# A change to a kernel

A Trainium2 kernel in Tile for eight cores. Each change is traced through the code before it is run; then its result is given, and at the end why.

## The inputs

From the reference program:

~~~python
kernel_name = 'mk_recurrent_d1_jaxref_r4_dbd21a'
_drawn_inputs = setup_float32
def setup_float32(seed: int=0):
    np.random.seed(seed)
    _w = jnp.asarray
    def _L0_attn_setup():
        import jax, jax.numpy as jnp
        import numpy as np
        K_FACTOR = 0.5
        key = jax.random.key(0)
        k1, k2, k3, k4 = jax.random.split(key, 4)
        B, S, H, I = (1, 512, 1024, 2752)
        x = jax.random.normal(k1, (B, S, H), dtype=jnp.float32)
        w_gate = jax.random.normal(k2, (I, H), dtype=jnp.float32) * 0.02
        w_up = jax.random.normal(k3, (I, H), dtype=jnp.float32) * 0.02
        w_down = jax.random.normal(k4, (H, I), dtype=jnp.float32) * 0.02
        return {'x': x, 'w_gate': w_gate, 'w_up': w_up, 'w_down': w_down}
    _L0_attn_in = _L0_attn_setup()
    def _L0_ffn_setup():
        import jax, jax.numpy as jnp
        import numpy as np
        D = 1024
        F = 2752
        B, S = (4, 512)
        key = jax.random.key(0)
        k_x, k_g, k_u, k_d = jax.random.split(key, 4)
        scale = 0.02
        return {'x': jax.random.normal(k_x, (B, S, D), dtype=jnp.float32), 'W_gate': jax.random.normal(k_g, (F, D), dtype=jnp.float32) * scale, 'W_up': jax.random.normal(k_u, (F, D), dtype=jnp.float32) * scale, 'W_down': jax.random.normal(k_d, (D, F), dtype=jnp.float32) * scale}
    _L0_ffn_in = _L0_ffn_setup()
    _d = {'L0_attn_x': _L0_attn_in['x'], 'L0_attn_w_gate': _L0_attn_in['w_gate'], 'L0_attn_w_up': _L0_attn_in['w_up'], 'L0_attn_w_down': _L0_attn_in['w_down'], 'L0_ffn_W_gate': _L0_ffn_in['W_gate'], 'L0_ffn_W_up': _L0_ffn_in['W_up'], 'L0_ffn_W_down': _L0_ffn_in['W_down']}
    _x0 = _d['L0_attn_x']
    _d['L0_attn_x'] = jax.random.normal(jax.random.fold_in(jax.random.key(0), 1), (4, 512, 1024), dtype=_x0.dtype)
    del _x0
    return _d
def setup_float32(seed=0):
    import zlib
    import numpy as np
    out = dict(_drawn_inputs(seed))
    spreads = {}
    factors = {}
    for name, (base, spread) in spreads.items():
        noise = np.random.default_rng([zlib.crc32(name.encode()), seed]).standard_normal(out[name].shape)
        drawn = base * np.exp(spread * noise) if base else spread * noise
        out[name] = jnp.asarray(drawn.astype(out[name].dtype))
    for name, factor in factors.items():
        out[name] = (out[name] * factor).astype(out[name].dtype)
    return out
def setup_inputs():
    return {k: jnp.asarray(v).astype(jnp.bfloat16) for k, v in setup_float32(0).items()}
~~~

## The kernel

This version passes the check below.

~~~python
import concourse.bass as bass
from concourse import mybir
from concourse.masks import make_identity
F32 = mybir.dt.float32
BF = mybir.dt.bfloat16
F16 = mybir.dt.float16
U16 = mybir.dt.uint16
A = mybir.AluOpType
AF = mybir.ActivationFunctionType
E = mybir.EngineType
ALL = ("core_a", "core_b", "hbm")
D = 1024
I = 2752
W = I // 8
KEEP = I - I // 2
NB = 22
NP = NB * 128
Q = I // 4
WIN = W - 32
LAST = Q - 32
PIECES = {
    0: ((0, 64), (64, 64), (128, 64), (192, 64), (256, 88)),
    1: ((0, 128), (128, 128), (256, 88)),
}
CHUNKS = ((0, 8), (8, 8), (16, 6))
ROUNDS = ((0, 0, D), (1, 0, 512), (1, 512, 256), (1, 768, 256))
RG = [list(range(8))]
MATS = ["L0_attn_w_gate", "L0_attn_w_up", "L0_ffn_W_gate", "L0_ffn_W_up", "L0_ffn_W_down", "L0_attn_w_down"]
def input_shard_spec():
    spec = {name: (ALL, None) for name in MATS if "W_gate" not in name and "W_up" not in name}
    spec["L0_attn_x"] = (("core_a", "core_b"), "hbm", None)
    return spec
def kernel(tc, ins, outs):
    nc = tc.nc
    x = ins["L0_attn_x"]
    out = outs[0]
    SYNC = mybir.DependencyInfo(mybir.DependencyClass.Sync, mybir.DependencyReason.DATA)
    with (
        tc.sbuf_pool(name="sb", bufs=1) as sb,
        tc.psum_pool(name="ps", bufs=1) as ps,
    ):
        ident = sb.tile([128, 128], BF, name="ident")
        make_identity(nc, ident[:])
        eps = sb.tile([128, 1], F32, name="eps")
        nc.vector.memset(eps[:], 1e-5)
        uniq = sb.tile([128, 1], F32, name="uniq")
        xs = sb.tile([128, 2, D], BF, name="xs")
        xnT = sb.tile([128, 8, 256], BF, name="xnT")
        hT = sb.tile([128, NB, 256], BF, name="hT")
        hTa = sb.tile([128, NB, 256], BF, name="hTa")
        sk = sb.tile([128, 4 * NP], BF, name="sk", tag="sk", bufs=1)
        s = [sk[:, t * NP:(t + 1) * NP] for t in range(2)]
        key = [sk[:, (2 + t) * NP:(3 + t) * NP].bitcast(F16) for t in range(2)]
        kb = [key[t].bitcast(U16) for t in range(2)]
        send_a = sb.tile([128, 2 * I + 6 * D], BF, name="send_a", tag="sendA", bufs=1)
        send_d = [sb.tile([128, NB * 128], BF, name=f"send_d{i}") for i in range(2)]
        nat = {}
        slots = {}
        last_tr = {}
        def by_rank(ap):
            return ap.rearrange("p (r f) -> p r f", r=8)
        def load_rows(m, a0, a1, engines=(nc.sync,), after=None):
            if m not in nat:
                nat[m] = sb.tile([128, 12 * 256], BF, name=f"nat{m}", tag="nat", bufs=2)
            w = ins[MATS[m]]
            for b in range(4):
                eng = engines[b * len(engines) // 4]
                part = nat[m][32 * b:32 * b + 32, :]
                cols = slice(256 * b, 256 * b + 256)
                if m == 5:
                    d_ = [eng.dma_start(out=part[:, 0:4 * Q].rearrange("i (a r k) -> i a r k", a=4, r=2)[:, :, r, :],
                                        in_=w[:, W * (4 * r + b):W * (4 * r + b + 1)].rearrange("(a i) k -> i a k", i=32))
                          for r in range(2)]
                elif m == 4:
                    d_ = [eng.dma_start(out=part[:, 0:4 * Q].rearrange("i (a k) -> i a k", a=4),
                                        in_=w[:, Q * b:Q * b + Q].rearrange("(a i) k -> i a k", i=32))]
                elif m >= 2:
                    wv = w[:, :].rearrange("(b k) d -> k b d", b=4)
                    d_ = []
                    for j in range(a0, a1):
                        o = part[:, j * D:(j + 1) * D].rearrange("i (b d) -> i b d", b=4)
                        d_.append(eng.dma_start(out=o, in_=wv[bass.ds(offs[j], 32), :, cols]))
                else:
                    v = part.rearrange("i (a d) -> i a d", a=12)
                    n = min(a1, 10)
                    d_ = [eng.dma_start(out=v[:, a0:n, :], in_=w[32 * a0:32 * n, cols].rearrange("(a i) d -> i a d", i=32))]
                    if a1 == 11:
                        d_.append(eng.dma_start(out=v[:, 10, :], in_=w[WIN:W, cols]))
                if after is not None:
                    for q in d_:
                        tc.add_manual_dep(q.ins, last_tr[after].ins.name, SYNC, reason="load order")
        def send_ap(m, i):
            if m >= 4:
                k0, n = CHUNKS[i]
                return send_d[m - 4][:, k0 * 128:(k0 + n) * 128]
            if m >= 2:
                o = 2 * I + ((m - 2) * 3 + i) * D
                return send_a[:, o:o + D]
            off, w = PIECES[m][i]
            return send_a[:, m * I + off * 8:m * I + (off + w) * 8]
        def turn(m, i):
            if m == 5:
                k0, n = CHUNKS[i]
                iv = nat[m][:, 0:4 * Q].rearrange("p (a r k) -> p r a k", a=4, r=2)
                ov = send_d[1][:].rearrange("p (c r a d) -> p r a c d", r=2, a=4, d=32)
                c0, c1 = k0 // 2, min((k0 + n) // 2, 10)
                for r in range(2):
                    last_tr[m, i] = nc.vector.transpose(
                        ov[:, r, :, c0:c1, :], iv[:, r, :, 32 * c0:32 * c1].rearrange("p a (c i) -> p a c i", i=32))
                    if i == 2:
                        last_tr[m, i] = nc.vector.transpose(ov[:, r, :, 10, :], iv[:, r, :, WIN:W])
                return
            if m == 4:
                k0, n = CHUNKS[i]
                iv = nat[m][:, 0:4 * Q].rearrange("p (a k) -> p a k", a=4)
                ov = send_d[0][:].rearrange("p (c a d) -> p a c d", a=4, d=32)
                nf = n if i < 2 else n - 1
                last_tr[m, i] = nc.vector.transpose(
                    ov[:, :, k0:k0 + nf, :], iv[:, :, 32 * k0:32 * (k0 + nf)].rearrange("p a (c i) -> p a c i", i=32))
                if i == 2:
                    nc.vector.transpose(ov[:, :, 21, :], iv[:, :, LAST:Q])
                    tail = send_d[0][:, 21 * 128:22 * 128]
                    last_tr[m, i] = nc.vector.tensor_scalar(tail, tail, uniq[:], None, A.mult)
                return
            if m >= 2:
                sv = send_ap(m, i).rearrange("p (c b i) -> p b c i", c=8, b=4)
                nv = nat[m][:, i * D:(i + 1) * D].rearrange("p (b c d) -> p b c d", b=4, c=8)
                last_tr[m, i] = nc.vector.transpose(sv, nv)
                return
            off, w = PIECES[m][i]
            sv = send_ap(m, i).rearrange("p (c f) -> p c f", c=8)
            nv = nat[m][:].rearrange("p (a c d) -> p a c d", a=12, d=32)
            nfull = w // 32
            a0 = off // 32
            last_tr[m, i] = nc.vector.transpose(sv[:, :, 0:32 * nfull].rearrange("p c (a i) -> p a c i", i=32), nv[:, a0:a0 + nfull])
            if w % 32:
                last_tr[m, i] = nc.vector.transpose(sv[:, :, w - 32:w], nv[:, 10])
        def slot_tile(name):
            return sb.tile([128, 8 * D], BF, name=name, tag="slot", bufs=6)
        def width(m, i):
            return CHUNKS[i][1] * 128 if m >= 4 else D
        def send_piece(cc, k, sem):
            inc = cc.remote_dma_broadcast_einops(slots[k], send_ap(*k), remote_sem=sem, repeat="R p f -> S p R f")
            cc.wait_inc(sem, inc, acquire=[slots[k]])
        def gather(m):
            tiles = [slot_tile(f"slot{m}_{i}") for i in range(3)]
            for i in range(3):
                slots[m, i] = by_rank(tiles[i][:, 0:8 * width(m, i)])
            with tc.collective(replica_groups=RG, shared_outs=[u[:] for u in tiles], sems=3) as cc:
                for i in range(3):
                    send_piece(cc, (m, i), cc.sems[i])
        hflat = hTa[:].rearrange("p a b -> p (a b)")
        dump = [hflat[:, t * NP:(t + 1) * NP] for t in range(2)]
        cand = sb.tile([128, 1], F32, name="cand")
        cnt = sb.tile([128, 1], F32, name="cnt")
        stp = sb.tile([128, 1], F32, name="stp")
        nb = sb.tile([128, 1], F32, name="nb")
        sm = sb.tile([128, 1], F32, name="sm")
        sg1 = sb.tile([128, 1], F32, name="sg1")
        thr = sb.tile([128, 2], F32, name="thr")
        half = sb.tile([128, 1], F32, name="half")
        its = [iter(range(15)), iter(range(15))]
        def constants():
            nc.vector.memset(cand[:], 16384.0)
            nc.vector.memset(nb[:], 0.5 - 16384.0)
            nc.vector.memset(half[:], 0.5 + NP - I)
            for v in s + kb:
                nc.gpsimd.memset(v[:, 10 * 256:NP].rearrange("p (r i) -> p r i", i=32)[:, :, 0:8], 0)
            nc.vector.memset(uniq[:], 1.0)
            for b in range(4):
                nc.vector.memset(uniq[32 * b:32 * b + 16, :], 0.0)
        def search_dve():
            it = next(its[0])
            step = 8192.0 / (1 << it)
            nc.vector.tensor_scalar(dump[0], kb[0], cand[:], None, A.is_ge, A.add, accum_out=cnt[:])
            if it < 14:
                nc.vector.tensor_scalar(stp[:], cnt[:], float(KEEP), 2 * step, A.is_ge, A.mult)
                nc.vector.scalar_tensor_tensor(cand[:], stp[:], -step, cand[:], A.add, A.add)
            else:
                nc.vector.tensor_scalar(stp[:], cnt[:], float(KEEP), -1.0, A.is_ge, A.add)
                nc.vector.tensor_tensor(thr[:, 0:1], stp[:], cand[:], A.add)
        def search_act():
            it = next(its[1])
            step = 8192.0 / (1 << it)
            nc.scalar.activation(dump[1], kb[1], AF.Sign, bias=nb[:], accum_out=sm[:])
            nc.scalar.activation(sg1[:], sm[:], AF.Sign, bias=half[:])
            if it < 14:
                nc.scalar.activation(nb[:], sg1[:], AF.Identity, bias=nb[:], scale=-step)
        def search_end():
            nc.vector.tensor_scalar(stp[:], sg1[:], 0.0, -0.5, A.is_gt, A.add)
            nc.vector.tensor_tensor(thr[:, 1:2], stp[:], nb[:], A.subtract)
        st = [sb.tile([128, 2, 6], F32, name=f"st{t}") for t in range(2)]
        mv = [sb.tile([128, 2], F32, name=f"mv{t}") for t in range(2)]
        rs = [sb.tile([128, 1], F32, name=f"rs{t}") for t in range(2)]
        xn = [sb.tile([128, D], BF, name=f"xn{t}", tag="xn", bufs=2) for t in range(2)]
        def ln_stats(t):
            for j in range(2):
                nc.vector.bn_stats(st[t][:, j, :], xs[:, t, j * 512:(j + 1) * 512])
            nc.vector.bn_aggr(mv[t][:], st[t][:].rearrange("p a b -> p (a b)"))
            nc.scalar.activation(rs[t][:], mv[t][:, 1:2], AF.Sqrt, bias=eps[:])
        def ln_apply(t):
            nc.vector.reciprocal(rs[t][:], rs[t][:])
            nc.vector.tensor_scalar(xn[t][:].rearrange("p (c b d) -> p b c d", b=4, d=32),
                                    xs[:, t, :].rearrange("p (b c d) -> p b c d", b=4, d=32),
                                    mv[t][:, 0:1], rs[t][:], A.subtract, A.mult)
        def x_transposes(t):
            p = ps.tile([128, 8, 128], BF, name="tpx", tag="tp", bufs=2)
            for c in range(8):
                nc.tensor.transpose(p[:, c, :], xn[t][:, c * 128:(c + 1) * 128], ident[:])
            dst = xnT[:, :, t * 128:(t + 1) * 128]
            if t == 0:
                nc.scalar.copy(dst.bitcast(F32), p[:].bitcast(F32))
            else:
                nc.vector.tensor_copy(dst, p[:])
        def warm(n):
            p = ps.tile([128, 512], F32, name="warm", tag="mm", bufs=6)
            for i in range(n):
                nc.tensor.matmul(p[:, 0:128], lhsT=ident[:], rhs=ident[:], start=True, stop=True)
        def nop():
            pass
        def hidden(m, i, mid=nop):
            off, w = PIECES[m][i]
            sv = slots[m, i].rearrange("p r (c f) -> p r c f", c=8)
            per = 512 // w
            for r0 in range(0, 8, per):
                r1 = min(8, r0 + per)
                n = (r1 - r0) * w
                for t in range(2):
                    p = ps.tile([128, 512], F32, name="mm", tag="mm", bufs=6)
                    for c in range(8):
                        if c == 4 and r0 == 0 and t == 0:
                            mid()
                        nc.tensor.matmul(p[:, 0:n], lhsT=xnT[:, c, t * 128:(t + 1) * 128],
                                         rhs=sv[:, r0:r1, c, :], start=(c == 0), stop=(c == 7))
                    pv = p[:, 0:n].rearrange("p (r f) -> p r f", f=w)
                    nf = w // 32
                    def parts(ap):
                        v = ap.rearrange("p (c r i) -> p r c i", r=8, i=32)
                        yield v[:, r0:r1, off // 32:off // 32 + nf, :], pv[:, :, 0:32 * nf].rearrange("p r (c i) -> p r c i", i=32)
                        if w % 32:
                            yield v[:, r0:r1, 10, 8:32], pv[:, :, 32 * nf:w]
                    if m == 0:
                        for o, v in parts(s[t]):
                            nc.scalar.activation(o, v, AF.Silu)
                        for o, v in parts(key[t]):
                            nc.scalar.activation(o, v, AF.Silu)
                    else:
                        for o, v in parts(s[t]):
                            nc.vector.tensor_tensor(o, v, o, A.mult)
                    fill()
        def magnitudes(t):
            nc.vector.tensor_scalar(kb[t], kb[t], 0x7FFF, None, A.bitwise_and)
        def ffn(m, i):
            k0, n = CHUNKS[i]
            for q in range(0, n, 2):
                p = ps.tile([128, 512], F32, name="mm", tag="mm", bufs=6)
                for r in range(2):
                    for c in range(8):
                        nc.tensor.matmul(p[:, r * 256:(r + 1) * 256], lhsT=slots[m, i][:, q + r, c * 128:(c + 1) * 128],
                                         rhs=xnT[:, c, :], start=(c == 0), stop=(c == 7))
                hv = hT[:, k0 + q:k0 + q + 2, :].rearrange("p a b -> p (a b)")
                if m == 2:
                    nc.scalar.activation(hv, p[:], AF.Silu)
                else:
                    nc.vector.tensor_tensor(hv, p[:], hv, A.mult)
                fill()
        def mask(t, i):
            c = slice(i * NP // 2, (i + 1) * NP // 2)
            nc.vector.scalar_tensor_tensor(s[t][:, c], kb[t][:, c], thr[:, t:t + 1], s[t][:, c], A.is_ge, A.mult)
        def mask_transposes(t):
            for q in range(0, NB, 8):
                n = min(8, NB - q)
                p = ps.tile([128, 8, 128], BF, name="tph", tag="tp", bufs=2)
                for k in range(q, q + n):
                    nc.tensor.transpose(p[:, k - q, :], s[t][:, k * 128:(k + 1) * 128], ident[:])
                nc.scalar.copy(hTa[:, q:q + n, t * 128:(t + 1) * 128].bitcast(F32), p[:, 0:n, :].bitcast(F32))
        S0, S1 = search_dve, search_act
        def T(m, i):
            return lambda: turn(m, i)
        def M(t, i):
            return lambda: mask(t, i)
        plan = {
            (0, 0): [T(0, 3), T(0, 4)], (0, 2): [T(1, 0)], (0, 4): [T(1, 1)], (0, 6): [T(1, 2)],
            (1, 0): [S1], (1, 1): [T(2, 0)], (1, 2): [S1, S0], (1, 3): [T(2, 1)], (1, 4): [S1], (1, 5): [T(2, 2)],
            (1, 6): [S1, S0], (1, 8): [S1, S0], (1, 10): [S1, S0], (1, 11): [T(3, 0)],
            (2, 0): [S1, T(3, 1)], (2, 1): [S0], (2, 2): [S1, T(3, 2)], (2, 3): [S0], (2, 4): [S1, S0], (2, 5): [S0],
            (2, 6): [S1, S0], (2, 7): [S0], (2, 8): [S1, S0], (2, 9): [S0], (2, 10): [S1],
            (3, 0): [S1, T(4, 0)], (3, 1): [T(4, 1)], (3, 2): [S1, T(4, 2)], (3, 3): [S0], (3, 4): [S1, S0], (3, 5): [S0],
            (3, 6): [M(0, 0)], (3, 7): [T(5, 0)], (3, 8): [M(0, 1), search_end], (3, 9): [T(5, 1)], (3, 10): [T(5, 2), M(1, 0), M(1, 1)],
        }
        place = [0, 0]
        def stage(m):
            place[:] = [m, 0]
        def fill():
            for call in plan.pop(tuple(place), []):
                call()
            place[1] += 1
        with tc.manual_schedule(engines={E.PE, E.DVE, E.Activation}):
            first = [slot_tile(f"first{u}") for u in range(6)]
            for i in range(5):
                slots[0, i] = by_rank(first[i // 2][:, 4096 * (i % 2):4096 * (i % 2) + 64 * PIECES[0][i][1]])
            for i in range(3):
                slots[1, i] = by_rank(first[3 + i][:, 0:64 * PIECES[1][i][1]])
            load_rows(0, 0, 2, engines=(nc.sync, nc.scalar))
            nc.sync.dma_start(out=xs[:, 0, :], in_=x[0, 0:128, :])
            nc.scalar.dma_start(out=xs[:, 1, :], in_=x[0, 128:256, :])
            load_rows(0, 2, 6)
            with tc.collective(replica_groups=RG, shared_outs=[u[:] for u in first], sems=8) as cc:
                warm(36)
                turn(0, 0)
                send_piece(cc, (0, 0), cc.sems[0])
                load_rows(0, 6, 11, after=(0, 0))
                ln_stats(0)
                turn(0, 1)
                send_piece(cc, (0, 1), cc.sems[1])
                ln_apply(0)
                x_transposes(0)
                warm(10)
                ln_stats(1)
                turn(0, 2)
                send_piece(cc, (0, 2), cc.sems[2])
                load_rows(1, 0, 11, after=(0, 2))
                ln_apply(1)
                constants()
                stage(0)
                hidden(0, 0, lambda: x_transposes(1))
                send_piece(cc, (0, 3), cc.sems[3])
                send_piece(cc, (0, 4), cc.sems[4])
                hidden(0, 1)
                pid = nc.sync.partition_id()
                p6 = pid % 6
                offs = [32 * pid, 32 * pid + 256, nc.s_assert_within(32 * p6 - 16 * (p6 // 5) + 512, 512, LAST)]
                send_piece(cc, (1, 0), cc.sems[5])
                load_rows(2, 0, 3, after=(1, 0))
                hidden(0, 2)
                send_piece(cc, (1, 1), cc.sems[6])
                hidden(0, 3)
                send_piece(cc, (1, 2), cc.sems[7])
                load_rows(3, 0, 3, after=(1, 2))
                hidden(0, 4)
            magnitudes(1)
            magnitudes(0)
            stage(1)
            hidden(1, 0)
            hidden(1, 1)
            gather(2)
            load_rows(4, 0, 4)
            hidden(1, 2)
            stage(2)
            ffn(2, 0)
            gather(3)
            load_rows(5, 0, 4)
            ffn(2, 1)
            ffn(2, 2)
            stage(3)
            ffn(3, 0)
            gather(4)
            ffn(3, 1)
            ffn(3, 2)
            gather(5)
            assert not plan
            g = {}
            o16 = [sb.tile([128, D], BF, name=f"o16_{t}", tag="xn", bufs=2) for t in range(2)]
            ov = out[:, :, :].rearrange("a b d -> (a b) d").rearrange("(r t p) d -> t p r d", t=2, p=128)
            def down(m, h, t, cs, wn):
                p = ps.tile([128, 512], F32, name="mm", tag="mm", bufs=6)
                for k in range(NB):
                    j = k // 8
                    wv = slots[m, j].rearrange("p r (b d) -> p r b d", d=128)[:, cs // 128:(cs + wn) // 128, k - 8 * j, :]
                    nc.tensor.matmul(p[:, 0:wn], lhsT=h[:, k, t * 128:(t + 1) * 128], rhs=wv, start=(k == 0), stop=(k == NB - 1))
                return p
            def ffn_down(t, cs, wn):
                p = down(4, hT, t, cs, wn)
                g[t, cs] = sb.tile([128, 512], F32, name=f"g{t}_{cs}", tag="g", bufs=3)
                nc.scalar.activation(g[t, cs][:, 0:wn], p[:, 0:wn], AF.Silu)
            def attn_down(t, cs, wn):
                p = down(5, hTa, t, cs, wn)
                hs = slice(cs, cs + wn)
                gv = g[t, cs // 512 * 512][:, cs % 512:cs % 512 + wn]
                nc.vector.tensor_tensor(gv, p[:, 0:wn], gv, A.mult)
                nc.vector.tensor_tensor(o16[t][:, hs], gv, xs[:, t, hs], A.add)
            recvs = {}
            def ship(cc, k):
                t, c0, wid = ROUNDS[k]
                recv = recvs[k]
                inc = cc.remote_dma_broadcast_einops(recv, o16[t][:, c0:c0 + wid], remote_sem=cc.sems[k], repeat="R p f -> S p R f")
                cc.wait_inc(cc.sems[k], inc, acquire=[recv])
                nc.sync.dma_start(out=ov[t][:, :, c0:c0 + wid], in_=recv)
            ffn_down(0, 0, 512)
            mask_transposes(0)
            ffn_down(0, 512, 512)
            mask_transposes(1)
            land = [sb.tile([128, 4 * NP], BF, name="land0", tag="sk", bufs=1),
                    sb.tile([128, 2 * I + 6 * D], BF, name="land1", tag="sendA", bufs=1)]
            used = [0, 0]
            for k, (t, c0, wid) in enumerate(ROUNDS):
                recvs[k] = by_rank(land[t][:, used[t]:used[t] + 8 * wid])
                used[t] += 8 * wid
            with tc.collective(replica_groups=RG, shared_outs=[land[0][:], land[1][:]], sems=len(ROUNDS)) as cc:
                attn_down(0, 0, 512)
                attn_down(0, 512, 512)
                ship(cc, 0)
                ffn_down(1, 0, 512)
                attn_down(1, 0, 512)
                ship(cc, 1)
                ffn_down(1, 512, 512)
                attn_down(1, 512, 256)
                ship(cc, 2)
                attn_down(1, 768, 256)
                ship(cc, 3)
~~~

## The check

Each version is built for the chip and then run in the instruction-level simulator with its race detector on. The run must end, and the outputs must be finite and agree with the reference within bounds. A version can fail by a data race, a semaphore race, a deadlock, NaN or inf, wrong values, a read of memory that it has not written, or a refusal by the build. The simulator fills memory that was never written with NaN and refuses most reads of bytes that still belong to an earlier tile. Tile gives a tile its slot at its first write; tiles of one tag take their slots in the order in which the code first writes them, while other ready work may be reordered; a deadlock over slots is found when the kernel is built.

## Change 1, to the kernel above

~~~diff
--- before.py
+++ after.py
@@ -19,8 +19,8 @@
 WIN = W - 32
 LAST = Q - 32
 PIECES = {
-    0: ((0, 64), (64, 64), (128, 64), (192, 64), (256, 88)),
-    1: ((0, 128), (128, 128), (256, 88)),
+    0: ((0, 32), (32, 32), (64, 64), (128, 64), (192, 64), (256, 88)),
+    1: ((0, 64), (64, 64), (128, 128), (256, 88)),
 }
 CHUNKS = ((0, 8), (8, 8), (16, 6))
 ROUNDS = ((0, 0, D), (1, 0, 512), (1, 512, 256), (1, 768, 256))
@@ -193,9 +193,10 @@
         mv = [sb.tile([128, 2], F32, name=f"mv{t}") for t in range(2)]
         rs = [sb.tile([128, 1], F32, name=f"rs{t}") for t in range(2)]
         xn = [sb.tile([128, D], BF, name=f"xn{t}", tag="xn", bufs=2) for t in range(2)]
-        def ln_stats(t):
-            for j in range(2):
-                nc.vector.bn_stats(st[t][:, j, :], xs[:, t, j * 512:(j + 1) * 512])
+        def ln_stats(t, j):
+            nc.vector.bn_stats(st[t][:, j, :], xs[:, t, j * 512:(j + 1) * 512])
+            if j == 0:
+                return
             nc.vector.bn_aggr(mv[t][:], st[t][:].rearrange("p a b -> p (a b)"))
             nc.scalar.activation(rs[t][:], mv[t][:, 1:2], AF.Sqrt, bias=eps[:])
         def ln_apply(t):
@@ -218,18 +219,16 @@
                 nc.tensor.matmul(p[:, 0:128], lhsT=ident[:], rhs=ident[:], start=True, stop=True)
         def nop():
             pass
-        def hidden(m, i, mid=nop):
+        def hidden(m, i, ts=(0, 1)):
             off, w = PIECES[m][i]
             sv = slots[m, i].rearrange("p r (c f) -> p r c f", c=8)
-            per = 512 // w
+            per = min(8, 512 // w)
             for r0 in range(0, 8, per):
                 r1 = min(8, r0 + per)
                 n = (r1 - r0) * w
-                for t in range(2):
+                for t in ts:
                     p = ps.tile([128, 512], F32, name="mm", tag="mm", bufs=6)
                     for c in range(8):
-                        if c == 4 and r0 == 0 and t == 0:
-                            mid()
                         nc.tensor.matmul(p[:, 0:n], lhsT=xnT[:, c, t * 128:(t + 1) * 128],
                                          rhs=sv[:, r0:r1, c, :], start=(c == 0), stop=(c == 7))
                     pv = p[:, 0:n].rearrange("p (r f) -> p r f", f=w)
@@ -280,7 +279,7 @@
         def M(t, i):
             return lambda: mask(t, i)
         plan = {
-            (0, 0): [T(0, 3), T(0, 4)], (0, 2): [T(1, 0)], (0, 4): [T(1, 1)], (0, 6): [T(1, 2)],
+            (0, 3): [T(0, 4)], (0, 4): [T(0, 5)], (0, 6): [T(1, 0)], (0, 7): [T(1, 1)], (0, 9): [T(1, 2)], (0, 11): [T(1, 3)],
             (1, 0): [S1], (1, 1): [T(2, 0)], (1, 2): [S1, S0], (1, 3): [T(2, 1)], (1, 4): [S1], (1, 5): [T(2, 2)],
             (1, 6): [S1, S0], (1, 8): [S1, S0], (1, 10): [S1, S0], (1, 11): [T(3, 0)],
             (2, 0): [S1, T(3, 1)], (2, 1): [S0], (2, 2): [S1, T(3, 2)], (2, 3): [S0], (2, 4): [S1, S0], (2, 5): [S0],
@@ -297,55 +296,65 @@
             place[1] += 1
         with tc.manual_schedule(engines={E.PE, E.DVE, E.Activation}):
             first = [slot_tile(f"first{u}") for u in range(6)]
-            for i in range(5):
-                slots[0, i] = by_rank(first[i // 2][:, 4096 * (i % 2):4096 * (i % 2) + 64 * PIECES[0][i][1]])
-            for i in range(3):
-                slots[1, i] = by_rank(first[3 + i][:, 0:64 * PIECES[1][i][1]])
-            load_rows(0, 0, 2, engines=(nc.sync, nc.scalar))
+            for m in range(2):
+                for i, (off, w) in enumerate(PIECES[m]):
+                    o = 64 * (off % 128)
+                    slots[m, i] = by_rank(first[3 * m + off // 128][:, o:o + 64 * w])
             nc.sync.dma_start(out=xs[:, 0, :], in_=x[0, 0:128, :])
-            nc.scalar.dma_start(out=xs[:, 1, :], in_=x[0, 128:256, :])
+            load_rows(0, 0, 2)
+            nc.sync.dma_start(out=xs[:, 1, :], in_=x[0, 128:256, :])
             load_rows(0, 2, 6)
-            with tc.collective(replica_groups=RG, shared_outs=[u[:] for u in first], sems=8) as cc:
+            with tc.collective(replica_groups=RG, shared_outs=[u[:] for u in first], sems=10) as cc:
                 warm(36)
+                ln_stats(0, 0)
                 turn(0, 0)
                 send_piece(cc, (0, 0), cc.sems[0])
-                load_rows(0, 6, 11, after=(0, 0))
-                ln_stats(0)
+                ln_stats(0, 1)
                 turn(0, 1)
                 send_piece(cc, (0, 1), cc.sems[1])
                 ln_apply(0)
                 x_transposes(0)
-                warm(10)
-                ln_stats(1)
+                warm(6)
+                ln_stats(1, 0)
+                ln_stats(1, 1)
                 turn(0, 2)
                 send_piece(cc, (0, 2), cc.sems[2])
-                load_rows(1, 0, 11, after=(0, 2))
+                load_rows(0, 6, 11, after=(0, 2))
                 ln_apply(1)
+                stage(0)
+                hidden(0, 0, (0,))
+                x_transposes(1)
+                turn(0, 3)
+                send_piece(cc, (0, 3), cc.sems[3])
                 constants()
-                stage(0)
-                hidden(0, 0, lambda: x_transposes(1))
-                send_piece(cc, (0, 3), cc.sems[3])
+                hidden(0, 1, (0,))
+                hidden(0, 0, (1,))
+                hidden(0, 1, (1,))
                 send_piece(cc, (0, 4), cc.sems[4])
-                hidden(0, 1)
+                load_rows(1, 0, 11, after=(0, 4))
+                hidden(0, 2)
+                send_piece(cc, (0, 5), cc.sems[5])
                 pid = nc.sync.partition_id()
                 p6 = pid % 6
                 offs = [32 * pid, 32 * pid + 256, nc.s_assert_within(32 * p6 - 16 * (p6 // 5) + 512, 512, LAST)]
-                send_piece(cc, (1, 0), cc.sems[5])
-                load_rows(2, 0, 3, after=(1, 0))
-                hidden(0, 2)
-                send_piece(cc, (1, 1), cc.sems[6])
                 hidden(0, 3)
-                send_piece(cc, (1, 2), cc.sems[7])
-                load_rows(3, 0, 3, after=(1, 2))
+                send_piece(cc, (1, 0), cc.sems[6])
+                load_rows(2, 0, 3, after=(1, 1))
+                send_piece(cc, (1, 1), cc.sems[7])
                 hidden(0, 4)
+                send_piece(cc, (1, 2), cc.sems[8])
+                hidden(0, 5)
+                send_piece(cc, (1, 3), cc.sems[9])
+                load_rows(3, 0, 3, after=(1, 3))
             magnitudes(1)
             magnitudes(0)
             stage(1)
             hidden(1, 0)
             hidden(1, 1)
+            hidden(1, 2)
             gather(2)
             load_rows(4, 0, 4)
-            hidden(1, 2)
+            hidden(1, 3)
             stage(2)
             ffn(2, 0)
             gather(3)
~~~

### Trace

1. Hunks in order.
 - `PIECES`: matrix 0 goes from five to six pieces (32, 32, 64, 64, 64, 88) and matrix 1 from three to four (64, 64, 128, 88). This touches `send_a` offsets, `slots`, matmul widths and PSUM columns.
 - `ln_stats(t, j)`: split in halves; touches `st`, `mv`, `rs`.
 - `hidden(m, i, ts)`: loses `mid`, gains a choice of halves, and clamps `per` to 8.
 - `plan`: new keys for stage 0.
 - Slot assignment: `first[3 * m + off // 128]` at column `64 * (off % 128)`.
 - Loads: `xs` half 1 and all of `load_rows(0, 0, 2)` move to sync; `after` keys change.
 - Collective: `sems=10`.
 - Body: new order of turns, sends, `constants()` and `hidden` calls, with an extra `hidden(1, 2)` before `gather(2)`.

2. Do the pieces tile the width? Matrix 0: 32+32+64+64+64+88 = 344 = `W`. Matrix 1: 64+64+128+88 = 344. Offsets are contiguous in both. `send_ap` gives `m * I + off * 8` to `m * I + (off + w) * 8`, so piece (0,1) is columns 256..512 and piece (0,5) is 2048..2752 = `I`. Matrix 1 starts at 2752. No overlap.

3. Slots by hand, each `first` tile being 8192 columns.
 - (0,0): first[0] 0..2048. (0,1): 2048..4096. (0,2): 4096..8192.
 - (0,3): first[1] 0..4096. (0,4): 4096..8192. (0,5): first[2] 0..5632.
 - (1,0): first[3] 0..4096. (1,1): 4096..8192. (1,2): first[4] 0..8192. (1,3): first[5] 0..5632.
 
 All are disjoint and inside the tile. `by_rank` gives f = 8w, which equals the width of `send_ap`. The receiving view `p r (c f)` with c=8 has f=w, matching the sender's `p (c f)`.

4. Does `turn` handle a 32-wide piece? Here `nfull = 1`, and `sv[:, :, 0:32]` becomes [128,1,8,32]; `nv[:, a0:a0 + 1]` is [128,1,8,32]. For (0,1), a0 = 1. Both are loaded by `load_rows(0, 0, 2)`. Piece (0,2) reads a=2,3 and (0,3) reads a=4,5, both from `load_rows(0, 2, 6)`. Piece (0,4) reads 6,7 and (0,5) reads 8,9,10, from `load_rows(0, 6, 11, after=(0, 2))`, written in the code before either turn. For (0,5) the tail goes to `sv[:, :, 56:88]`, source rows from `WIN` = 312 = 256+56, so its overlap with columns 56..64 carries the same values, on one engine. Every read block has a loader.

5. Fill count of stage 0. `stage(0)` comes before the first `hidden`.
 - `hidden(0, 0, (0,))`: per = min(8,16) = 8, one trip, fill 0.
 - `hidden(0, 1, (0,))`: fill 1. `hidden(0, 0, (1,))`: fill 2. `hidden(0, 1, (1,))`: fill 3, which emits T(0,4).
 - `hidden(0, 2)`: fill 4 emits T(0,5); fill 5.
 - `hidden(0, 3)`: fill 6 emits T(1,0); fill 7 emits T(1,1).
 - `hidden(0, 4)`: fills 8, 9; 9 emits T(1,2).
 - `hidden(0, 5)`: w=88, per=5, r0 = 0 and 5, two halves: fills 10..13; 11 emits T(1,3).
 
 Keys 3, 4, 6, 7, 9, 11 are all consumed.

6. Is any piece sent before its turn is written? (0,0)..(0,3) have explicit `turn` calls just before. (0,4) is sent after fill 3, (0,5) after fill 5, (1,0) and (1,1) after fill 7, (1,2) after fill 9, (1,3) after fill 13. The `after` keys (0,2), (0,4), (1,1), (1,3) all exist in `last_tr` when `load_rows` looks them up. `offs` is set before `load_rows(2, 0, 3, after=(1, 1))`.

7. Stage 1: (1,0) gives 2 fills, (1,1) 2, (1,2) w=128, per=4, gives 4, and (1,3) gives 4. That is 12, as the old 4+4+4. `gather(2)` comes after eight fills, so T(2,0), T(2,1), T(2,2) at 1, 3, 5 are written. T(3,0) at 11 precedes `gather(3)`, and T(3,1), T(3,2) fall in `ffn(2, 0)` before it. `assert not plan` holds.

8. The two `nat` slots: nat2 needs nat0's readers finished, the last being T(0,5), earlier on VectorE than T(1,1). nat3 needs nat1's readers, the last being T(1,3), which its `after` names. Sync's loads then wait in this chain: (0,2) needs rows 2..6; (0,4) needs the load released by (0,2); (1,1) needs the load released by (0,4); (1,3) likewise. No load waits on a turn that needs a later load.

9. Could the held order of PE, DVE and ACT make a cycle? PE runs `hidden(0, 0, (0,))`, waiting on every core's piece (0,0), then `x_transposes(1)`. VectorE's copy to `xnT` half 1 waits for PE, and `turn(0, 3)` stands behind it. Piece (0,0) needs only `turn(0, 0)`, before that copy on every core. Next PE needs piece (0,1), whose turn is also earlier, and (0,2), earlier too. Piece (0,3) is first needed by `hidden(0, 3)`, after the transposes. T(0,4) and later turns follow only VectorE work, since ACT, not VectorE, drains matrix 0's PSUM. Where the sends' waits are issued is not printed, but each send's turn is earlier in the traced order.

10. Is `xnT` half 0 ready for `hidden(0, 0, (0,))`? `x_transposes(0)` writes it through `nc.scalar.copy` earlier. Half 1 is first read by `hidden(0, 0, (1,))`, after `x_transposes(1)`, whose input comes from `ln_apply(1)`. `ln_stats(0, 0)` writes `st` half 0 and returns; `ln_stats(0, 1)` writes the other half and aggregates, before `ln_apply(0)`; the same for t=1. `xs` half 1 is still loaded whole, only from another queue. Tracked reads close this.

11. `constants()` now follows the first SiLU writes. Does a memset erase them? The memsets take `10 * 256:NP`, lanes 0..8 of each 32; `hidden(0, 0, (0,))` writes c = 0, columns 0..256, and `hidden(0, 5)` writes block 10 at 8:32 and blocks 8, 9. Disjoint, and together s and key are fully written. `uniq`, `cand`, `nb`, `half` are first read in stage 1 or later.

12. PSUM for w=32: n = 256 fp32, 1 KiB, inside one bank; each half has its own `mm` tile and its own `start=(c == 0)`, so the accumulation rule in the Trainium skill's page on PSUM is kept. Tag `mm` keeps 6 banks and `tp` 2, 8 in all. `parts` with nf=1 writes block `off // 32` = 0 or 1, agreeing with the (c r i) order. Matrix 1's multiplies address blocks 0-1, 2-3, 4-7, 8-10, already written by matrix 0.

13. `sems=10`: indices 0..9 are each used once, so no two pieces share a count. The Trainium skill gives 256 semaphores per core; how many the builder leaves for a collective is not printed. A six-buffer "slot" tag still sees six `first` tiles, then three per gather, released by `hidden(0, 5)` before `gather(2)` and by `hidden(1, 3)` before `gather(3)`. Send rows shrink to 512 B for w=32, still legal.

14. No fault was found. The riskiest new access is the half-1 read of `xnT` in `hidden(0, 0, (1,))`, closed by `x_transposes(1)` written before it. The remaining doubt is the builder's treatment of ten semaphores and of size-1 dims. The forecast is a pass.

Verdict before the run: it passes the check (chance of passing: 88 in 100).

### Result

The version passed the check.

## Why change 1 passed

A near version read memory that it had not written, or went out of bounds:

~~~text
concourse.bass_interp.WorkerFailure: Worker process crashed during simulation: 2 (exit code 1), 3 (exit code 1), 7 (exit code 1), 8 (exit code 1)
Worker 2 raised RuntimeError: Attempt to read data for sbuf tensor send_a_113 (id: 14) accessed memory that's uninitialized
(The other workers' errors are in this exception's `raised`, and on stderr.)
~~~

From that version to this one:

~~~diff
--- before.py
+++ after.py
@@ -352,7 +352,7 @@
             hidden(1, 0)
             hidden(1, 1)
+            hidden(1, 2)
             gather(2)
             load_rows(4, 0, 4)
-            hidden(1, 2)
             hidden(1, 3)
             stage(2)
~~~

The easiest place to break it was the hand-placed `plan`, which is keyed on how many times `fill()` has run. Splitting `PIECES[1]` cut `hidden(1, 0)` and `hidden(1, 1)` from four fills each to two each, because at w = 64 `per` is 8 and a single `r0` trip covers two halves. `gather(2)` sends `(2, 0)`, `(2, 1)` and `(2, 2)`, whose turns sit at `(1, 1)`, `(1, 3)` and `(1, 5)`.

The added `hidden(1, 2)` before `gather(2)` runs fills 4 to 7, so `T(2, 2)` is traced before its send. In the near version that line came after `gather(2)`. Only fills 0 to 3 had run, `send_piece` of `(2, 2)` was traced before its turn, and the later write could not feed that earlier read.

The message, a read of uninitialized `send_a_113`, fits this. It names the tensor and not the columns, which are likely 7552 to 8576 of `send_a`.

The deciding rule is that dependencies follow the traced order: a read traced ahead of its writer takes no data from it, and the message shows the result. In the kernel before the change the first two pieces of matrix 1, each 128 wide, gave eight fills before `gather(2)`, and that protected it.

On a chip. No chip run of this version is shown, and a pass in the simulator leaves that open.

The trace in hindsight. The forecast was right. Step 7 decided it: `gather(2)` "comes after eight fills", recounted as 2 + 2 + 4, so `T(2, 0)`, `T(2, 1)` and `T(2, 2)` precede it.

Step 9 has a false sentence: "T(0,4) and later turns follow only VectorE work". `T(0, 4)` stands behind VectorE's copy of the second `x_transposes` half, which waits for PE. From `T(2, 0)` on, turns also stand behind the m = 1 multiplies, which read PE's PSUM results. The absence of a cycle holds, as the pass shows.

Step 9 left the sends' waits open as "not printed"; in fact `cc.wait_inc` holds no engine by default. Step 13 left the builder's semaphore allowance open; the pass settles that `sems=10` was accepted.

To carry over. When a change alters the number of pieces or their widths in a schedule keyed by a call counter, recount the fills before each send and check that every turn it sends has already been emitted.
